# A change to a kernel

A Trainium2 kernel in raw Bass. Each change is traced through the code before it is run; then its result is given, and at the end why.

## The inputs

From the reference program:

~~~python
kernel_name = 'mk_xattn_seq_d1_seqx_r4_48f312'
~~~

The reference program's inputs, by name, type and shape:

~~~text
x: float32 [32, 256, 256]
ctx_1024: float32 [32, 77, 256]
mask_BxSxS2_bk0: bool [32, 256, 77]
L0_xattn_qn_w: float32 [256]
L0_xattn_qn_b: float32 [256]
L0_xattn_cn_w: float32 [256]
L0_xattn_cn_b: float32 [256]
L0_xattn_n2_w: float32 [256]
L0_xattn_n2_b: float32 [256]
L0_xattn_q_w: float32 [256, 256]
L0_xattn_kv_w: float32 [256, 512]
L0_xattn_proj_w: float32 [256, 256]
L0_xattn_proj_b: float32 [256]
L0_xattn_fc1_w: float32 [256, 1024]
L0_xattn_fc1_b: float32 [1024]
L0_xattn_fc2_w: float32 [1024, 256]
L0_xattn_fc2_b: float32 [256]
~~~

## The kernel

This version passes the check below. Parts that the changes do not touch are left out, as marked.

~~~python
import concourse.bass as bass
from concourse import mybir
from contextlib import ExitStack
def xattn_block(nc, x, ctx, mask, qn_w, qn_b, cn_w, cn_b, n2_w, n2_b, q_w, kv_w, proj_w, proj_b,
                fc1_w, fc1_b, fc2_w, fc2_b, out):
    F32 = mybir.dt.float32
    F32R = mybir.dt.float32r
    BF16 = mybir.dt.bfloat16
    ALU = mybir.AluOpType
    ACT = mybir.ActivationFunctionType
    X = mybir.AxisListType.X
    B, N, C = x.shape
    M = ctx.shape[1]
    HID = fc1_w.shape[1]
    H, D = 16, 16
    P = 128
# ... lines 17 to 19 left out
    NB = 2
    PAIRS = B // NB
    TT = NB * N // P
    KC = C // P
    HC = HID // P
    G = H * D // P
    HG = H // G
    UNITS = TT * G
    BG = NB * G
# ... lines 29 to 33 left out
    with es:
        def sb(name, shape, dt=F32):
            return es.enter_context(nc.sbuf_tensor(name, shape, dt))
        def sem(name):
            return es.enter_context(nc.semaphore(name))
        qw_hi, qw_lo = sb("qw_hi", [P, KC, C], F32R), sb("qw_lo", [P, KC, C], F32R)
        kvw_hi, kvw_lo = sb("kvw_hi", [P, KC, 2 * C], F32R), sb("kvw_lo", [P, KC, 2 * C], F32R)
        pw_hi, pw_lo = sb("pw_hi", [P, KC, C], F32R), sb("pw_lo", [P, KC, C], F32R)
        w1_hi, w1_lo = sb("w1_hi", [P, KC, HID], F32R), sb("w1_lo", [P, KC, HID], F32R)
        w2_hi, w2_lo = sb("w2_hi", [P, HC, C], F32R), sb("w2_lo", [P, HC, C], F32R)
        vecs = sb("vecs", [P, 6, KC])
        fc1b = sb("fc1b", [P, HC])
        bias = sb("bias", [P, 2 * G + HC])
        bv = sb("bv", [M, C])
        projb = sb("projb", [P, C])
        fc2b = sb("fc2b", [P, C])
# ... lines 50 to 53 left out
        neg_half = sb("neg_half", [P, TT + NB])
        eps = sb("eps", [P, TT + NB])
        NP = 4
        stage = sb("stage", [P, 6144])
        probs = [stage[:, u * HG * MP:(u + 1) * HG * MP].rearrange("p (h m) -> p h m", m=MP)
                 for u in range(NP)]
        flat = [p.rearrange("p h m -> p (h m)") for p in probs]
        o1 = NP * HG * MP
# ... lines 62 to 66 left out
        raw_at = [0, KC * C, 3 * KC * C, 4 * KC * C, 4 * KC * C + KC * HID]
        raw_q = stage[:, raw_at[0]:raw_at[1]].rearrange("p (k n) -> p k n", k=KC)
        raw_kv = stage[:, raw_at[1]:raw_at[2]].rearrange("p (k n) -> p k n", k=KC)
        raw_p = stage[:, raw_at[2]:raw_at[3]].rearrange("p (k n) -> p k n", k=KC)
        raw_w1 = stage[:, raw_at[3]:raw_at[4]].rearrange("p (k n) -> p k n", k=KC)
        raw_w2 = stage[:, raw_at[4]:6144].rearrange("p (k n) -> p k n", k=HC)
        xin = [sb(f"xin{k}", [P, TT, C]) for k in range(2)]
        x1 = [sb(f"x1_{k}", [P, TT, C]) for k in range(2)]
        ctxin = sb("ctxin", [M, NB, C])
        xn = sb("xn", [P, TT, C])
        cn = sb("cn", [M, NB, C])
        stats = sb("stats", [P, TT + NB, 6])
        moms = sb("moms", [P, TT + NB, 2])
        rstd = sb("rstd", [P, TT + NB])
        stats2 = sb("stats2", [P, TT, 6])
        moms2 = sb("moms2", [P, TT, 2])
        rstd2 = sb("rstd2", [P, TT])
        hn = xn
        xT_hi, xT_lo = sb("xT_hi", [P, KC, TN], F32R), sb("xT_lo", [P, KC, TN], F32R)
        hT_hi, hT_lo = sb("hT_hi", [P, KC, TN], F32R), sb("hT_lo", [P, KC, TN], F32R)
        cT_hi, cT_lo = sb("cT_hi", [P, KC, NB * M], F32R), sb("cT_lo", [P, KC, NB * M], F32R)
        q_hi, q_lo = sb("q_hi", [P, G, TN], F32R), sb("q_lo", [P, G, TN], F32R)
        k_hi = sb("k_hi", [P, G, NB, M])
        k_lo = sb("k_lo", [P, G, NB, M])
        kd_hi = sb("kd_hi", [P, BG, HG * M], F32R)
        kd_lo = sb("kd_lo", [P, BG, HG * M], F32R)
        v_rows = sb("v_rows", [MP, NB * C])
        v_rep = sb("v_rep", [P, BG, NM, D])
        vd = sb("vd", [P, BG, NM, HG * D])
        mask_u8 = sb("mask_u8", [P, TT, M], mask.dtype)
        mask_b = [sb(f"mask_b{k}", [P, TT, M], BF16) for k in range(2)]
        rmax = [sb(f"rmax{k}", [P, HG]) for k in range(2)]
        carrier = sb("carrier", [P, 1])
        rsum = sb("rsum", [P, HG])
        rinv = [sb(f"rinv{k}", [P, HG, D]) for k in range(NP)]
        rinvT = sb("rinvT", [P, N])
        o_f = sb("o_f", [P, N])
        oT_hi, oT_lo = sb("oT_hi", [P, G, TN], F32R), sb("oT_lo", [P, G, TN], F32R)
        g_hi, g_lo = sb("g_hi", [P, HC, TN], F32R), sb("g_lo", [P, HC, TN], F32R)
        v_dram = nc.dram_tensor("v_dram", [2, NB * H, MP, D], F32, kind="Internal").ap()
        S = [es.enter_context(nc.psum_tensor(f"S{k}", [P, 2, 512], F32)) for k in range(2)]
        T = es.enter_context(nc.psum_tensor("T", [P, 512], F32))
        Q = es.enter_context(nc.psum_tensor("Q", [P, 512], F32))
        F = [es.enter_context(nc.psum_tensor(f"F{k}", [P, 512], F32)) for k in range(2)]
        consts = sem("consts")
        w_loaded = sem("w_loaded")
        bias_mm = sem("bias_mm")
        w_hi_done = sem("w_hi_done")
        setup_done = sem("setup_done")
        x_loaded = sem("x_loaded")
        ctx_loaded = sem("ctx_loaded")
        mask_loaded = sem("mask_loaded")
        mask_ready = sem("mask_ready")
        stats_done = sem("stats_done")
        moms_done = sem("moms_done")
        rstd_step = sem("rstd_step")
        xn_done = sem("xn_done")
        cn_done = sem("cn_done")
        xb_done = sem("xb_done")
        cT_mm = sem("cT_mm")
        cT_hi_done = sem("cT_hi_done")
        cT_lo_done = sem("cT_lo_done")
        xT_mm = sem("xT_mm")
        xT_hi_done = sem("xT_hi_done")
        xT_lo_done = sem("xT_lo_done")
        k_mm = sem("k_mm")
        k_step = sem("k_step")
        kd_done = sem("kd_done")
        v_mm = sem("v_mm")
        v_rows_done = sem("v_rows_done")
        v_stored = sem("v_stored")
        v_gathered = sem("v_gathered")
        vd_done = sem("vd_done")
        q_mm = sem("q_mm")
        q_hi_done = sem("q_hi_done")
        q_lo_done = sem("q_lo_done")
        s_mm = sem("s_mm")
        max_done = sem("max_done")
        shifted = sem("shifted")
        exp_done = sem("exp_done")
        sum_done = sem("sum_done")
        rinv_done = sem("rinv_done")
        pT_mm = sem("pT_mm")
        pT_done = sem("pT_done")
        o_mm = sem("o_mm")
        rinvT_done = sem("rinvT_done")
        o_scaled = sem("o_scaled")
        o_hi_done = sem("o_hi_done")
        o_lo_done = sem("o_lo_done")
        proj_mm = sem("proj_mm")
        x1_done = sem("x1_done")
        stats2_done = sem("stats2_done")
        moms2_done = sem("moms2_done")
        rstd2_step = sem("rstd2_step")
        hn_done = sem("hn_done")
        x1b_done = sem("x1b_done")
        hT_mm = sem("hT_mm")
        hT_hi_done = sem("hT_hi_done")
        hT_lo_done = sem("hT_lo_done")
        f1_mm = sem("f1_mm")
        gelu_done = sem("gelu_done")
        g_hi_done = sem("g_hi_done")
        g_lo_done = sem("g_lo_done")
# ... lines 170 to 182 stand in the diff
            body(0, 0, False, True)
            body(1, 1, True, True)
            with eng.Fori(0, PAIRS // 2 - 2) as i:
                body(2 * i + 2, 0, True, True)
                body(2 * i + 3, 1, True, True)
            body(PAIRS - 2, 0, True, True)
            body(PAIRS - 1, 1, True, False)
        block = es.enter_context(nc.Block())
# ... lines 191 to 211 stand in the diff
                sp.dma_start(dst, src.rearrange("(k p) n -> p k n", p=P)).then_inc(w_loaded, 16)
            load_pair(0, 0)
            spread_v(0, 0)
            def body(j, par, mlp, prep):
                if prep:
                    load_pair(j + 1, 1 - par)
                    spread_v(j + 1, 1 - par)
                if mlp:
                    store(j - 1, 1 - par, 0)
                    store(j - 1, 1 - par, 1)
            pairs_of(sp, body)
            store(PAIRS - 1, 1, 0)
            store(PAIRS - 1, 1, 1)
            sp.wait_ge(y_stored, 32 * PAIRS)
            sp.wait_ge(v_stored, 16 * PAIRS)
        @block.gpsimd
        def _(pool):
            pool.memset(ident[:], 0.0).then_inc(consts, 1)
            pool.memset(head_of[:], 1.0).then_inc(consts, 1)
            pool.memset(chunk_head[:], 1.0).then_inc(consts, 1)
            pool.memset(neg_half[:], -0.5).then_inc(consts, 1)
            pool.memset(eps[:], EPS).then_inc(consts, 1)
            pool.memset(v_rows[:], 0.0).then_inc(consts, 1)
            pool.memset(moms[:], 1.0).then_inc(consts, 1)
            pool.wait_ge(consts, 7)
            pool.affine_select(out=ident[:], in_=ident[:], compare_op=ALU.not_equal, fill=1.0, base=0,
                               pattern=[[-1, P]], channel_multiplier=1).then_inc(consts, 1)
            pool.affine_select(out=head_of[:], in_=head_of[:], compare_op=ALU.is_ge, fill=0.0, base=0,
                               pattern=[[-D, HG]], channel_multiplier=1).then_inc(consts, 1)
            pool.affine_select(out=chunk_head[:], in_=chunk_head[:], compare_op=ALU.is_ge, fill=0.0, base=0,
                               pattern=[[P, NM], [-MP, HG]], channel_multiplier=1).then_inc(consts, 1)
            pool.wait_ge(consts, 10)
            pool.affine_select(out=head_of[:], in_=head_of[:], compare_op=ALU.is_ge, fill=0.0, base=D - 1,
                               pattern=[[D, HG]], channel_multiplier=-1).then_inc(consts, 1)
# ... lines 246 to 291 stand in the diff
            rstd_x(0)
            add_proj_b(0, 0)
            for bg in range(BG):
                spread_k(0, bg)
            for bg in range(BG):
                spread_v(0, bg)
            def body(j, par, mlp, prep):
                if mlp:
                    add_fc2_b(j - 1, 1 - par)
                if prep:
                    rstd_x(j + 1)
                low_o(j, 0)
                if prep:
                    add_proj_b(j + 1, 1 - par)
                low_o(j, 1)
                if prep:
                    for bg in range(BG):
                        spread_k(j + 1, bg)
                    spread_v(j + 1, 0)
                low_o(j, 2)
                if prep:
                    spread_v(j + 1, 1)
                    spread_v(j + 1, 2)
                low_o(j, 3)
                rstd_h(j)
                if prep:
                    spread_v(j + 1, 3)
            pairs_of(pool, body)
            add_fc2_b(PAIRS - 1, 1)
        @block.scalar
        def _(act):
            for k, v in enumerate((qn_w, qn_b, cn_w, cn_b, n2_w, n2_b)):
                act.dma_start(vecs[:, k], v.rearrange("(k p) -> p k", p=P), allow_slow_non_contiguous=True).then_inc(w_loaded, 16)
            act.dma_start(fc1b[:], fc1_b.rearrange("(k p) -> p k", p=P), allow_slow_non_contiguous=True).then_inc(w_loaded, 16)
            act.dma_start(projb[:], proj_b.unsqueeze(0).to_broadcast([P, C])).then_inc(w_loaded, 16)
            act.dma_start(fc2b[:], fc2_b.unsqueeze(0).to_broadcast([P, C])).then_inc(w_loaded, 16)
            act.wait_ge(w_loaded, 14 * 16)
            for hi, raw, nw in ((qw_hi, raw_q, 0), (kvw_hi, raw_kv, 2), (w1_hi, raw_w1, 4)):
                for k in range(KC):
                    act.activation(hi[:, k], raw[:, k], ACT.Copy, scale=vecs[:, nw, k:k + 1]).then_inc(w_hi_done, 1)
# ... lines 332 to 371 stand in the diff
            act.wait_ge(setup_done, SETUP)
            cT_high(0)
            xT_high(0, 0)
            xT_high(0, 1)
            q_high(0, 0)
            q_high(0, 1)
            def body(j, par, mlp, prep):
                for u in range(4):
                    exp(j, u)
                for s in range(3):
                    pT_copy(j, 0, s)
                rinvT_copy(j, 0)
                if mlp:
# ... lines 385 to 421 left out
                pT_copy(j, 3, 0)
                if mlp:
                    gelu(j - 1, 7)
                pT_copy(j, 3, 1)
                pT_copy(j, 3, 2)
                rinvT_copy(j, 3)
            pairs_of(act, body)
            hT_high(PAIRS - 1, 0)
            hT_high(PAIRS - 1, 1)
            for k in range(HC):
                gelu(PAIRS - 1, k)
        @block.vector
        def _(dve):
# ... lines 435 to 553 stand in the diff
            dve.tensor_copy(ident_bf[:], ident[:]).then_inc(setup_done, 1)
            dve.wait_ge(bias_mm, 2)
            dve.tensor_copy(bias[:, 0:2 * G], F[0][:, 0:2 * G]).then_inc(setup_done, 1)
            dve.tensor_tensor(bias[:, 2 * G:], F[0][:, 2 * G:2 * G + HC], fc1b[:], ALU.add).then_inc(setup_done, 1)
            dve.tensor_copy(bv[:], F[1][0:M, 0:C]).then_inc(setup_done, 1)
            done = 0
            for hi, lo, raw, nw in ((qw_hi, qw_lo, raw_q, 0), (kvw_hi, kvw_lo, raw_kv, 2), (w1_hi, w1_lo, raw_w1, 4)):
                for k in range(KC):
                    done += 1
                    dve.wait_ge(w_hi_done, done)
                    dve.scalar_tensor_tensor(out=lo[:, k], in0=raw[:, k], scalar=vecs[:, nw, k:k + 1],
                                             in1=hi[:, k].bitcast(F32), op0=ALU.mult, op1=ALU.subtract).then_inc(setup_done, 1)
            for hi, lo, raw in ((pw_hi, pw_lo, raw_p), (w2_hi, w2_lo, raw_w2)):
                done += 1
                dve.wait_ge(w_hi_done, done)
                low(lo[:], raw, hi[:]).then_inc(setup_done, 1)
            dve.wait_ge(setup_done, SETUP - NP)
            for u in range(NP):
# ... lines 572 to 656 left out
            hT_low(PAIRS - 1, 0)
            hT_low(PAIRS - 1, 1)
            for k in range(HC):
                g_low(PAIRS - 1, k)
            add_x1(PAIRS - 1, 1, 0)
            add_x1(PAIRS - 1, 1, 1)
        @block.tensor
        def _(pe):
            def product(dst, terms, inc=None):
                n = 0
                for (a_hi, a_lo), (b_hi, b_lo) in terms:
                    for a, b in ((a_hi, b_hi), (a_hi, b_lo), (a_lo, b_hi)):
                        last = pe.matmul(dst, a, b, start=(n == 0), stop=(n == 3 * len(terms) - 1))
# ... lines 670 to 688 stand in the diff
                                   [((kvw_hi[:, k, cols], kvw_lo[:, k, cols]), (cT_hi[:, k], cT_lo[:, k])) for k in range(KC)])
                last.then_inc(k_mm, 1)
            def v_proj(j):
                for b in range(NB):
                    rows = slice(b * M, (b + 1) * M)
                    last = product(Q[0:M, b * C:(b + 1) * C],
# ... lines 695 to 701 stand in the diff
            def scores(j, par, u):
# ... lines 703 to 712 stand in the diff
                    pe.matmul(dst.rearrange("p (h m) -> p h m", m=M), ident_bf[:],
                              mask_b[par][:, 2 * b + t].unsqueeze(1).to_broadcast([P, HG // 2, M]), start=True, stop=False)
                    pe.matmul(dst, q_hi[:, g, tok], kd_hi[:, bg, cols], start=False, stop=False)
                    pe.matmul(dst, q_hi[:, g, tok], kd_lo[:, bg, cols], start=False, stop=False)
# ... lines 717 to 762 stand in the diff
                if t % 2:
                    last.then_inc(f2_mm, 1)
            pe.wait_ge(w_loaded, 14 * 16)
            n = 0
            for raw, nb, cnt in ((raw_q, 1, G), (raw_kv, 3, G), (raw_w1, 5, HC)):
                for m in range(cnt):
                    for k in range(KC):
                        last = pe.matmul(F[0][:, n:n + 1], raw[:, k, m * P:(m + 1) * P], vecs[:, nb, k:k + 1],
                                         start=(k == 0), stop=(k == KC - 1))
                    n += 1
            last.then_inc(bias_mm, 1)
            for k in range(KC):
                last = pe.matmul(F[1][0:M, 0:C], vecs[:, 3, k:k + 1].to_broadcast([P, M]), raw_kv[:, k, C:],
                                 start=(k == 0), stop=(k == KC - 1))
# ... lines 777 to 795 stand in the diff
                scores(j, par, 2)
# ... lines 797 to 803 stand in the diff
                    hT(j - 1, 1)
                pT(j, 1, 0)
# ... lines 806 to 847 stand in the diff
                if mlp:
                    fc1(j - 1, 4)
                pT(j, 2, 1)
                if mlp:
# ... lines 852 to 858 stand in the diff
                pT(j, 3, 0)
                if mlp:
                    fc1(j - 1, 7)
                pT(j, 3, 1)
# ... lines 863 to 874 stand in the diff
            pairs_of(pe, body)
            last_pair = PAIRS - 1
            hT(last_pair, 0)
            hT(last_pair, 1)
            for k in range(HC):
                fc1(last_pair, k)
            for t in range(TT):
                fc2(last_pair, t)
CONSTS = 12
SETUP = 1 + 3 + 8 + 4
_INS = ['x', 'ctx_1024', 'mask_BxSxS2_bk0', 'L0_xattn_qn_w', 'L0_xattn_qn_b', 'L0_xattn_cn_w', 'L0_xattn_cn_b',
        'L0_xattn_n2_w', 'L0_xattn_n2_b', 'L0_xattn_q_w', 'L0_xattn_kv_w', 'L0_xattn_proj_w', 'L0_xattn_proj_b',
# ... lines 887 to 903 left out
~~~

## The check

Each version is built for the chip and then run in the instruction-level simulator with its race detector on. The run must end, and the outputs must be finite and agree with the reference within bounds. A version can fail by a data race, a semaphore race, a deadlock, NaN or inf, wrong values, a read of memory that it has not written, or a refusal by the build. The simulator fills memory that was never written with NaN and refuses most reads of bytes that still belong to an earlier tile.

## Change 1, to the kernel above

~~~diff
--- before.py
+++ after.py
@@ -170,13 +170,8 @@
         f2_mm = sem("f2_mm")
         y_done = sem("y_done")
         y_stored = sem("y_stored")
-        def wait(eng, s, n):
-            if not isinstance(n, int) or n > 0:
-                eng.wait_ge(s, n)
-        def wait_alone(sp, s, n):
-            if not isinstance(n, int):
-                sp.wait_ge(w_loaded, 16)
-            wait(sp, s, n)
+        def least(n):
+            return max(n, 0) if isinstance(n, int) else n
         def min_pair(j):
             return min(j, PAIRS) if isinstance(j, int) else j
         def pairs_of(eng, body):
@@ -191,21 +186,25 @@
         @block.sync
         def _(sp):
             def load_pair(j, par):
-                wait_alone(sp, x1_done, 2 * (j - 1))
+                sp.wait_ge(w_loaded, 16)
+                sp.wait_ge(x1_done, least(2 * (j - 1)))
                 sp.dma_start(xin[par][:], x.rearrange("b (t p) c -> p (b t) c", p=P)[:, bass.ts(j, TT), :]).then_inc(x_loaded, 16)
-                wait_alone(sp, cn_done, NB * j)
+                sp.wait_ge(w_loaded, 16)
+                sp.wait_ge(cn_done, NB * j)
                 sp.dma_start(ctxin[:], ctx.rearrange("b m c -> m b c")[:, bass.ts(j, NB), :]).then_inc(ctx_loaded, 16)
-                wait_alone(sp, mask_ready, j)
+                sp.wait_ge(w_loaded, 16)
+                sp.wait_ge(mask_ready, j)
                 sp.dma_start(mask_u8[:], mask.rearrange("b (t p) m -> p (b t) m", p=P)[:, bass.ts(j, TT), :]).then_inc(mask_loaded, 16)
             def spread_v(j, par):
-                wait(sp, v_rows_done, j + 1)
+                sp.wait_ge(v_rows_done, j + 1)
                 sp.dma_start(v_dram[par].rearrange("x m d -> m x d"), v_rows[:].rearrange("m (x d) -> m x d", d=D)).then_inc(v_stored, 16)
-                wait(sp, v_stored, 16 * (j + 1))
-                wait(sp, vd_done, BG * j)
+                sp.wait_ge(v_stored, 16 * (j + 1))
+                sp.wait_ge(vd_done, BG * j)
                 sp.dma_start(v_rep[:], v_dram[par].rearrange("(g h) m d -> g (h m) d", h=HG)
                              .rearrange("g (c p) d -> p g c d", p=P)).then_inc(v_gathered, 16)
             def store(j, par, half):
-                wait_alone(sp, y_done, 2 * j + half + 1)
+                sp.wait_ge(w_loaded, 16)
+                sp.wait_ge(y_done, 2 * j + half + 1)
                 dst = out.rearrange("b (t p) c -> p (b t) c", p=P)
                 sp.dma_start(dst[:, bass.ds(j * TT + half * 2, 2), :], x1[par][:, 2 * half:2 * half + 2]).then_inc(y_stored, 16)
             for k, (dst, src) in enumerate(((raw_q, q_w), (raw_kv, kv_w), (raw_w1, fc1_w), (raw_p, proj_w), (raw_w2, fc2_w))):
@@ -246,46 +245,47 @@
             pool.affine_select(out=chunk_head[:], in_=chunk_head[:], compare_op=ALU.is_ge, fill=0.0, base=MP - 1,
                                pattern=[[-P, NM], [MP, HG]], channel_multiplier=-1).then_inc(consts, 1)
             pool.wait_ge(consts, CONSTS)
-            def rstd_of(var, dst, step, done, need, n):
-                wait(pool, *need)
-                pool.tensor_tensor(dst, var, eps[:, 0:n], ALU.add).then_inc(step, 1)
-                wait(pool, step, done + 1)
-                pool.tensor_tensor(dst, dst, neg_half[:, 0:n], ALU.pow).then_inc(step, 1)
             def rstd_x(j):
-                wait(pool, xn_done, TT * j)
-                wait(pool, cn_done, NB * j)
-                rstd_of(moms[:, :, 1], rstd[:], rstd_step, 2 * j, (moms_done, (TT + NB) * (j + 1)), TT + NB)
+                pool.wait_ge(xn_done, TT * j)
+                pool.wait_ge(cn_done, NB * j)
+                pool.wait_ge(moms_done, (TT + NB) * (j + 1))
+                pool.tensor_tensor(rstd[:], moms[:, :, 1], eps[:], ALU.add).then_inc(rstd_step, 1)
+                pool.wait_ge(rstd_step, 2 * j + 1)
+                pool.tensor_tensor(rstd[:], rstd[:], neg_half[:], ALU.pow).then_inc(rstd_step, 1)
             def rstd_h(j):
-                wait(pool, hn_done, TT * j)
-                rstd_of(moms2[:, :, 1], rstd2[:], rstd2_step, 2 * j, (moms2_done, TT * (j + 1)), TT)
+                pool.wait_ge(hn_done, TT * j)
+                pool.wait_ge(moms2_done, TT * (j + 1))
+                pool.tensor_tensor(rstd2[:], moms2[:, :, 1], eps[:, 0:TT], ALU.add).then_inc(rstd2_step, 1)
+                pool.wait_ge(rstd2_step, 2 * j + 1)
+                pool.tensor_tensor(rstd2[:], rstd2[:], neg_half[:, 0:TT], ALU.pow).then_inc(rstd2_step, 1)
             def add_proj_b(j, par):
-                wait(pool, xn_done, TT * (j + 1))
+                pool.wait_ge(xn_done, TT * (j + 1))
                 pool.tensor_tensor(xin[par][:], xin[par][:], projb[:].unsqueeze(1).to_broadcast([P, TT, C]),
                                    ALU.add).then_inc(xb_done, 1)
             def add_fc2_b(j, par):
-                wait(pool, hn_done, TT * (j + 1))
+                pool.wait_ge(hn_done, TT * (j + 1))
                 pool.tensor_tensor(x1[par][:], x1[par][:], fc2b[:].unsqueeze(1).to_broadcast([P, TT, C]),
                                    ALU.add).then_inc(x1b_done, 1)
             def spread_k(j, bg):
                 b, g = divmod(bg, G)
-                wait(pool, k_step, (G + 2) * (j + 1))
-                wait(pool, s_mm, UNITS * (j - 1) + 2 * bg + 2)
+                pool.wait_ge(k_step, (G + 2) * (j + 1))
+                pool.wait_ge(s_mm, least(UNITS * (j - 1) + 2 * bg + 2))
                 for part, src in ((kd_hi, k_hi), (kd_lo, k_lo)):
                     pool.tensor_tensor(part[:, bg].rearrange("p (h m) -> p h m", m=M),
                                        src[:, g, b].unsqueeze(1).to_broadcast([P, HG, M]),
                                        head_of[:].unsqueeze(2).to_broadcast([P, HG, M]), ALU.mult).then_inc(kd_done, 1)
             def spread_v(j, bg):
-                wait(pool, v_gathered, 16 * (j + 1))
-                wait(pool, o_mm, BG * (j - 1) + bg + 1)
+                pool.wait_ge(v_gathered, 16 * (j + 1))
+                pool.wait_ge(o_mm, least(BG * (j - 1) + bg + 1))
                 pool.tensor_tensor(vd[:, bg].rearrange("p c (h d) -> p c h d", d=D),
                                    v_rep[:, bg].unsqueeze(2).to_broadcast([P, NM, HG, D]),
                                    chunk_head[:].unsqueeze(3).to_broadcast([P, NM, HG, D]),
                                    ALU.mult).then_inc(vd_done, 1)
             def low_o(j, bg):
                 b, g = divmod(bg, G)
-                wait(pool, o_scaled, BG * j + bg + 1)
-                wait(pool, o_hi_done, BG * j + bg + 1)
-                wait(pool, proj_mm, 2 * (j - 1) + b + 1)
+                pool.wait_ge(o_scaled, BG * j + bg + 1)
+                pool.wait_ge(o_hi_done, BG * j + bg + 1)
+                pool.wait_ge(proj_mm, least(2 * (j - 1) + b + 1))
                 cols = slice(b * N, (b + 1) * N)
                 pool.tensor_tensor(oT_lo[:, g, cols], o_f[:], oT_hi[:, g, cols].bitcast(F32),
                                    ALU.subtract).then_inc(o_lo_done, 1)
@@ -332,40 +332,40 @@
             act.activation(pw_hi[:], raw_p, ACT.Copy).then_inc(w_hi_done, 1)
             act.activation(w2_hi[:], raw_w2, ACT.Copy).then_inc(w_hi_done, 1)
             def cT_high(j):
-                wait(act, cT_mm, j + 1)
-                wait(act, v_mm, j)
+                act.wait_ge(cT_mm, j + 1)
+                act.wait_ge(v_mm, j)
                 act.activation(cT_hi[:].rearrange("p k (b m) -> p k b m", m=M),
                                Q[:, 0:KC * NB * MP].rearrange("p (k b m) -> p k b m", k=KC, m=MP)[:, :, :, 0:M],
                                ACT.Copy).then_inc(cT_hi_done, 1)
             def xT_high(j, k):
-                wait(act, xT_mm, KC * j + k + 1)
-                wait(act, q_mm, G * j)
+                act.wait_ge(xT_mm, KC * j + k + 1)
+                act.wait_ge(q_mm, G * j)
                 act.activation(xT_hi[:, k], Q[:], ACT.Copy).then_inc(xT_hi_done, 1)
             def q_high(j, g):
-                wait(act, q_mm, G * j + g + 1)
-                wait(act, s_mm, UNITS * (j - 1) + 6 + 2 * g)
+                act.wait_ge(q_mm, G * j + g + 1)
+                act.wait_ge(s_mm, least(UNITS * (j - 1) + 6 + 2 * g))
                 act.activation(q_hi[:, g], Q[:], ACT.Identity, bias=bias[:, g:g + 1]).then_inc(q_hi_done, 1)
             def exp(j, u):
-                wait(act, shifted, UNITS * j + u + 1)
+                act.wait_ge(shifted, UNITS * j + u + 1)
                 act.activation(probs[u % NP][:, :, 0:M], probs[u % NP][:, :, 0:M], ACT.Exp, scale=SCALE).then_inc(exp_done, 1)
             def pT_copy(j, bg, s):
                 n = 1 if s == 2 else 2
-                wait(act, pT_mm, 3 * (BG * j + bg) + s + 1)
-                wait(act, o_mm, BG * j + bg - 1)
+                act.wait_ge(pT_mm, 3 * (BG * j + bg) + s + 1)
+                act.wait_ge(o_mm, least(BG * j + bg - 1))
                 act.activation(probsT[bg % 2][:, 2 * s:2 * s + n], T[:, 0:n * N].rearrange("p (c n) -> p c n", n=N),
                                ACT.Copy).then_inc(pT_done, 1)
             def rinvT_copy(j, bg):
-                wait(act, o_mm, BG * j + bg + 1)
-                wait(act, o_scaled, BG * j + bg)
+                act.wait_ge(o_mm, BG * j + bg + 1)
+                act.wait_ge(o_scaled, BG * j + bg)
                 act.activation(rinvT[:], Q[:, N:2 * N], ACT.Copy).then_inc(rinvT_done, 1)
             def hT_high(j, k):
-                wait(act, hT_mm, KC * j + k + 1)
-                wait(act, f1_mm, HC * j)
+                act.wait_ge(hT_mm, KC * j + k + 1)
+                act.wait_ge(f1_mm, HC * j)
                 act.activation(hT_hi[:, k], F[k][:], ACT.Copy).then_inc(hT_hi_done, 1)
             def gelu(j, k):
-                wait(act, f1_mm, HC * j + k + 1)
-                wait(act, g_lo_done, HC * j + max(k - 1, 0))
-                wait(act, f2_mm, 2 * j)
+                act.wait_ge(f1_mm, HC * j + k + 1)
+                act.wait_ge(g_lo_done, least(HC * j + max(k - 1, 0)))
+                act.wait_ge(f2_mm, 2 * j)
                 b1 = bias[:, 2 * G + k:2 * G + k + 1]
                 act.activation(g_f[k % 2][:], F[k % 2][:], ACT.Gelu, bias=b1).then_inc(gelu_done, 1)
                 act.activation(g_hi[:, k], F[k % 2][:], ACT.Gelu, bias=b1).then_inc(g_hi_done, 1)
@@ -435,119 +435,119 @@
             def low(dst, src, hi):
                 return dve.tensor_tensor(dst, src, hi.bitcast(F32), ALU.subtract)
             def ln_stats(j, par):
-                wait(dve, rstd_step, 2 * j)
-                wait(dve, x_loaded, 16 * (j + 1))
+                dve.wait_ge(rstd_step, 2 * j)
+                dve.wait_ge(x_loaded, 16 * (j + 1))
                 for t in range(TT):
                     dve.bn_stats(stats[:, t], xin[par][:, t]).then_inc(stats_done, 1)
-                wait(dve, ctx_loaded, 16 * (j + 1))
+                dve.wait_ge(ctx_loaded, 16 * (j + 1))
                 for b in range(NB):
                     dve.bn_stats(stats[0:M, TT + b], ctxin[:, b]).then_inc(stats_done, 1)
             def ln_moments(j):
-                wait(dve, stats_done, (TT + NB) * (j + 1))
+                dve.wait_ge(stats_done, (TT + NB) * (j + 1))
                 dve.memset(carrier[:], 0.0)
                 for t in range(TT):
                     dve.bn_aggr(moms[:, t], stats[:, t]).then_inc(moms_done, 1)
                 for b in range(NB):
                     dve.bn_aggr(moms[0:M, TT + b], stats[0:M, TT + b]).then_inc(moms_done, 1)
             def normalise(j, par):
-                wait(dve, rstd_step, 2 * (j + 1))
-                wait(dve, cT_mm, j)
+                dve.wait_ge(rstd_step, 2 * (j + 1))
+                dve.wait_ge(cT_mm, j)
                 for b in range(NB):
                     dve.tensor_scalar(cn[:, b], ctxin[:, b], moms[0:M, TT + b, 0:1], rstd[0:M, TT + b:TT + b + 1],
                                       ALU.subtract, ALU.mult).then_inc(cn_done, 1)
-                wait(dve, hT_mm, KC * (j - 1))
+                dve.wait_ge(hT_mm, least(KC * (j - 1)))
                 for t in range(TT):
                     dve.tensor_scalar(xn[:, t], xin[par][:, t], moms[:, t, 0:1], rstd[:, t:t + 1],
                                       ALU.subtract, ALU.mult).then_inc(xn_done, 1)
             def mask_bias(j, par):
-                wait(dve, mask_loaded, 16 * (j + 1))
-                wait(dve, s_mm, UNITS * (j - 1))
+                dve.wait_ge(mask_loaded, 16 * (j + 1))
+                dve.wait_ge(s_mm, least(UNITS * (j - 1)))
                 dve.tensor_scalar(mask_b[par][:], mask_u8[:], MASKED, None, ALU.mult).then_inc(mask_ready, 1)
             def cT_low(j):
-                wait(dve, cT_hi_done, j + 1)
+                dve.wait_ge(cT_hi_done, j + 1)
                 low(cT_lo[:].rearrange("p k (b m) -> p k b m", m=M),
                     Q[:, 0:KC * NB * MP].rearrange("p (k b m) -> p k b m", k=KC, m=MP)[:, :, :, 0:M],
                     cT_hi[:].rearrange("p k (b m) -> p k b m", m=M)).then_inc(cT_lo_done, 1)
             def xT_low(j, k):
-                wait(dve, xT_hi_done, KC * j + k + 1)
+                dve.wait_ge(xT_hi_done, KC * j + k + 1)
                 low(xT_lo[:, k], Q[:], xT_hi[:, k]).then_inc(xT_lo_done, 1)
             def k_split(j):
-                wait(dve, k_mm, j + 1)
-                wait(dve, kd_done, 2 * BG * j)
+                dve.wait_ge(k_mm, j + 1)
+                dve.wait_ge(kd_done, 2 * BG * j)
                 for g in range(G):
                     dve.tensor_scalar(k_lo[:, g].rearrange("p b m -> p (b m)"), Q[:, g * NB * M:(g + 1) * NB * M],
                                       bias[:, G + g:G + g + 1], None, ALU.add).then_inc(k_step, 1)
-                wait(dve, k_step, (G + 2) * j + G)
+                dve.wait_ge(k_step, (G + 2) * j + G)
                 dve.tensor_copy(k_hi[:].bitcast(F32R), k_lo[:]).then_inc(k_step, 1)
-                wait(dve, k_step, (G + 2) * j + G + 1)
+                dve.wait_ge(k_step, (G + 2) * j + G + 1)
                 dve.tensor_tensor(k_lo[:], k_lo[:], k_hi[:], ALU.subtract).then_inc(k_step, 1)
             def v_evacuate(j):
-                wait(dve, v_mm, j + 1)
-                wait(dve, v_stored, 16 * j)
+                dve.wait_ge(v_mm, j + 1)
+                dve.wait_ge(v_stored, 16 * j)
                 dve.tensor_tensor(v_rows[0:M].rearrange("p (b c) -> p b c", c=C), Q[0:M, :].rearrange("p (b c) -> p b c", c=C),
                                   bv[:].unsqueeze(1).to_broadcast([M, NB, C]), ALU.add).then_inc(v_rows_done, 1)
             def q_low(j, g):
-                wait(dve, q_hi_done, G * j + g + 1)
+                dve.wait_ge(q_hi_done, G * j + g + 1)
                 dve.scalar_tensor_tensor(out=q_lo[:, g], in0=Q[:], scalar=bias[:, g:g + 1],
                                          in1=q_hi[:, g].bitcast(F32), op0=ALU.add, op1=ALU.subtract).then_inc(q_lo_done, 1)
             def shift(j, u):
                 sc = S[u % 2][:, :, 0:HM].rearrange("p a (h m) -> p a h m", m=M)
                 mx = rmax[u % 2][:].rearrange("p (a h) -> p a h", a=2)
-                wait(dve, s_mm, UNITS * j + u + 1)
-                wait(dve, shifted, UNITS * j + u - 1)
+                dve.wait_ge(s_mm, UNITS * j + u + 1)
+                dve.wait_ge(shifted, least(UNITS * j + u - 1))
                 dve.tensor_reduce(mx, sc, X, ALU.max).then_inc(max_done, 1)
-                wait(dve, max_done, UNITS * j + u + 1)
-                wait(dve, pT_mm, 3 * (BG * j + (u - NP) // 2 + 1))
+                dve.wait_ge(max_done, UNITS * j + u + 1)
+                dve.wait_ge(pT_mm, least(3 * (BG * j + (u - NP) // 2 + 1)))
                 dve.tensor_tensor(probs[u % NP][:, :, 0:M].rearrange("p (a h) m -> p a h m", a=2), sc,
                                   mx.unsqueeze(3).to_broadcast([P, 2, HG // 2, M]), ALU.subtract).then_inc(shifted, 1)
             def row_sum(j, u):
-                wait(dve, exp_done, UNITS * j + u + 1)
-                wait(dve, rinv_done, UNITS * j + u)
+                dve.wait_ge(exp_done, UNITS * j + u + 1)
+                dve.wait_ge(rinv_done, UNITS * j + u)
                 dve.tensor_reduce(rsum[:], probs[u % NP][:, :, 0:M], X, ALU.add).then_inc(sum_done, 1)
-                wait(dve, sum_done, 2 * (UNITS * j + u) + 1)
-                wait(dve, o_mm, BG * j + (u - NP) // 2 + 1)
+                dve.wait_ge(sum_done, 2 * (UNITS * j + u) + 1)
+                dve.wait_ge(o_mm, least(BG * j + (u - NP) // 2 + 1))
                 dve.reciprocal(rsum[:], rsum[:]).then_inc(sum_done, 1)
-                wait(dve, sum_done, 2 * (UNITS * j + u + 1))
+                dve.wait_ge(sum_done, 2 * (UNITS * j + u + 1))
                 dve.tensor_copy(rinv[u % NP][:], rsum[:].unsqueeze(2).to_broadcast([P, HG, D])).then_inc(rinv_done, 1)
             def o_scale(j, bg):
-                wait(dve, rinvT_done, BG * j + bg + 1)
+                dve.wait_ge(rinvT_done, BG * j + bg + 1)
                 b, g = divmod(bg, G)
-                wait(dve, proj_mm, 2 * (j - 1) + b + 1)
+                dve.wait_ge(proj_mm, least(2 * (j - 1) + b + 1))
                 dve.tensor_tensor(oT_hi[:, g, b * N:(b + 1) * N], Q[:, 0:N], rinvT[:], ALU.mult).then_inc(o_hi_done, 1)
-                wait(dve, o_lo_done, BG * j + bg)
+                dve.wait_ge(o_lo_done, BG * j + bg)
                 dve.tensor_tensor(o_f[:], Q[:, 0:N], rinvT[:], ALU.mult).then_inc(o_scaled, 1)
             def add_x(j, par, half):
-                wait(dve, proj_mm, 2 * j + half + 1)
-                wait(dve, xb_done, j + 1)
-                wait(dve, y_stored, 32 * (j - 1))
+                dve.wait_ge(proj_mm, 2 * j + half + 1)
+                dve.wait_ge(xb_done, j + 1)
+                dve.wait_ge(y_stored, least(32 * (j - 1)))
                 dve.tensor_tensor(x1[par][:, 2 * half:2 * half + 2], Q[:].rearrange("p (t c) -> p t c", c=C),
                                   xin[par][:, 2 * half:2 * half + 2], ALU.add).then_inc(x1_done, 1)
             def h_stats(j, par, half):
-                wait(dve, x1_done, 2 * j + half + 1)
-                wait(dve, rstd2_step, 2 * j)
+                dve.wait_ge(x1_done, 2 * j + half + 1)
+                dve.wait_ge(rstd2_step, 2 * j)
                 for t in (2 * half, 2 * half + 1):
                     dve.bn_stats(stats2[:, t], x1[par][:, t]).then_inc(stats2_done, 1)
             def h_moments(j):
-                wait(dve, stats2_done, TT * (j + 1))
+                dve.wait_ge(stats2_done, TT * (j + 1))
                 dve.memset(carrier[:], 0.0)
                 for t in range(TT):
                     dve.bn_aggr(moms2[:, t], stats2[:, t]).then_inc(moms2_done, 1)
             def h_normalise(j, par):
-                wait(dve, rstd2_step, 2 * (j + 1))
-                wait(dve, xT_mm, KC * min_pair(j + 2))
+                dve.wait_ge(rstd2_step, 2 * (j + 1))
+                dve.wait_ge(xT_mm, KC * min_pair(j + 2))
                 for t in range(TT):
                     dve.tensor_scalar(hn[:, t], x1[par][:, t], moms2[:, t, 0:1], rstd2[:, t:t + 1],
                                       ALU.subtract, ALU.mult).then_inc(hn_done, 1)
             def hT_low(j, k):
-                wait(dve, hT_hi_done, KC * j + k + 1)
+                dve.wait_ge(hT_hi_done, KC * j + k + 1)
                 low(hT_lo[:, k], F[k][:], hT_hi[:, k]).then_inc(hT_lo_done, 1)
             def g_low(j, k):
-                wait(dve, gelu_done, HC * j + k + 1)
-                wait(dve, g_hi_done, HC * j + k + 1)
+                dve.wait_ge(gelu_done, HC * j + k + 1)
+                dve.wait_ge(g_hi_done, HC * j + k + 1)
                 low(g_lo[:, k], g_f[k % 2][:], g_hi[:, k]).then_inc(g_lo_done, 1)
             def add_x1(j, par, half):
-                wait(dve, f2_mm, 2 * j + half + 1)
-                wait(dve, x1b_done, j + 1)
+                dve.wait_ge(f2_mm, 2 * j + half + 1)
+                dve.wait_ge(x1b_done, j + 1)
                 dve.tensor_tensor(x1[par][:, 2 * half:2 * half + 2], F[half][:].rearrange("p (t c) -> p t c", c=C),
                                   x1[par][:, 2 * half:2 * half + 2], ALU.add).then_inc(y_done, 1)
             dve.wait_ge(consts, CONSTS)
@@ -670,19 +670,19 @@
                         n += 1
                 return last
             def cT(j):
-                wait(pe, cn_done, NB * (j + 1))
+                pe.wait_ge(cn_done, NB * (j + 1))
                 for k in range(KC):
                     for b in range(NB):
                         at = (k * NB + b) * MP
                         last = pe.transpose(Q[:, at:at + M], cn[:, b, k * P:(k + 1) * P], ident[0:M, 0:M])
                 last.then_inc(cT_mm, 1)
             def xT(j, k):
-                wait(pe, xn_done, TT * (j + 1))
+                pe.wait_ge(xn_done, TT * (j + 1))
                 for t in range(TT):
                     last = pe.transpose(Q[:, t * P:(t + 1) * P], xn[:, t, k * P:(k + 1) * P], ident[:])
                 last.then_inc(xT_mm, 1)
             def k_proj(j):
-                wait(pe, cT_lo_done, j + 1)
+                pe.wait_ge(cT_lo_done, j + 1)
                 for g in range(G):
                     cols = slice(g * P, (g + 1) * P)
                     last = product(Q[:, g * NB * M:(g + 1) * NB * M],
@@ -695,7 +695,7 @@
                                    [((cT_hi[:, k, rows], cT_lo[:, k, rows]), (kvw_hi[:, k, C:], kvw_lo[:, k, C:])) for k in range(KC)])
                 last.then_inc(v_mm, 1)
             def q_proj(j, g):
-                wait(pe, xT_lo_done, KC * (j + 1))
+                pe.wait_ge(xT_lo_done, KC * (j + 1))
                 cols = slice(g * P, (g + 1) * P)
                 product(Q[:], [((qw_hi[:, k, cols], qw_lo[:, k, cols]), (xT_hi[:, k], xT_lo[:, k]))
                                for k in range(KC)]).then_inc(q_mm, 1)
@@ -703,10 +703,10 @@
                 bg, t = divmod(u, 2)
                 b, g = divmod(bg, G)
                 tok = slice((2 * b + t) * P, (2 * b + t + 1) * P)
-                wait(pe, q_lo_done, G * j + g + 1)
-                wait(pe, kd_done, 2 * (BG * j + bg + 1))
-                wait(pe, mask_ready, j + 1)
-                wait(pe, shifted, UNITS * j + u - 1)
+                pe.wait_ge(q_lo_done, G * j + g + 1)
+                pe.wait_ge(kd_done, 2 * (BG * j + bg + 1))
+                pe.wait_ge(mask_ready, j + 1)
+                pe.wait_ge(shifted, least(UNITS * j + u - 1))
                 for a in range(2):
                     dst = S[u % 2][:, a, 0:HM]
                     cols = slice(a * HM, (a + 1) * HM)
@@ -717,46 +717,46 @@
                     last = pe.matmul(dst, q_lo[:, g, tok], kd_hi[:, bg, cols], start=False, stop=True)
                 last.then_inc(s_mm, 1)
             def pT(j, bg, s):
-                wait(pe, exp_done, UNITS * j + 2 * bg + 2)
-                wait(pe, pT_done, 3 * (BG * j + bg) + s)
+                pe.wait_ge(exp_done, UNITS * j + 2 * bg + 2)
+                pe.wait_ge(pT_done, 3 * (BG * j + bg) + s)
                 for c in range(2 * s, min(2 * s + 2, NM)):
                     for t in range(2):
                         at = (c % 2) * N + t * P
                         last = pe.transpose(T[:, at:at + P], flat[(2 * bg + t) % NP][:, c * P:(c + 1) * P], ident[:])
                 last.then_inc(pT_mm, 1)
             def attend(j, bg):
-                wait(pe, rinv_done, UNITS * j + 2 * bg + 2)
+                pe.wait_ge(rinv_done, UNITS * j + 2 * bg + 2)
                 for t in range(2):
                     pe.transpose(Q[:, N + t * P:N + (t + 1) * P],
                                  rinv[(2 * bg + t) % NP][:].rearrange("p h d -> p (h d)"), ident[:])
-                wait(pe, vd_done, BG * j + bg + 1)
-                wait(pe, pT_done, 3 * (BG * j + bg) + 3)
+                pe.wait_ge(vd_done, BG * j + bg + 1)
+                pe.wait_ge(pT_done, 3 * (BG * j + bg) + 3)
                 for c in range(NM):
                     last = pe.matmul(Q[:, 0:N], vd[:, bg, c], probsT[bg % 2][:, c], start=(c == 0), stop=(c == NM - 1))
                 last.then_inc(o_mm, 1)
             def project(j, half):
-                wait(pe, o_lo_done, BG * j + 2 * half + 2)
+                pe.wait_ge(o_lo_done, BG * j + 2 * half + 2)
                 for t in (2 * half, 2 * half + 1):
                     tok = slice(t * P, (t + 1) * P)
                     last = product(Q[:, (t % 2) * C:(t % 2 + 1) * C],
                                    [((oT_hi[:, g, tok], oT_lo[:, g, tok]), (pw_hi[:, g], pw_lo[:, g])) for g in range(G)])
                 last.then_inc(proj_mm, 1)
             def hT(j, k):
-                wait(pe, hn_done, TT * (j + 1))
-                wait(pe, y_done, 2 * j)
+                pe.wait_ge(hn_done, TT * (j + 1))
+                pe.wait_ge(y_done, 2 * j)
                 for t in range(TT):
                     last = pe.transpose(F[k][:, t * P:(t + 1) * P], hn[:, t, k * P:(k + 1) * P], ident[:])
                 last.then_inc(hT_mm, 1)
             def fc1(j, k):
-                wait(pe, hT_lo_done, KC * (j + 1))
+                pe.wait_ge(hT_lo_done, KC * (j + 1))
                 if k >= 2:
-                    wait(pe, g_hi_done, HC * j + k - 1)
+                    pe.wait_ge(g_hi_done, least(HC * j + k - 1))
                 cols = slice(k * P, (k + 1) * P)
                 product(F[k % 2][:], [((w1_hi[:, c, cols], w1_lo[:, c, cols]), (hT_hi[:, c], hT_lo[:, c]))
                                       for c in range(KC)]).then_inc(f1_mm, 1)
             def fc2(j, t):
-                wait(pe, g_hi_done, HC * j + 7 + t // 2)
-                wait(pe, g_lo_done, HC * (j + 1))
+                pe.wait_ge(g_hi_done, HC * j + 7 + t // 2)
+                pe.wait_ge(g_lo_done, HC * (j + 1))
                 tok = slice(t * P, (t + 1) * P)
                 last = product(F[t // 2][:, (t % 2) * C:(t % 2 + 1) * C],
                                [((g_hi[:, k, tok], g_lo[:, k, tok]), (w2_hi[:, k], w2_lo[:, k])) for k in range(HC)])
@@ -777,19 +777,19 @@
             last.then_inc(bias_mm, 1)
             pe.wait_ge(setup_done, SETUP)
             cT(0)
-            wait(pe, cT_lo_done, 1)
+            pe.wait_ge(cT_lo_done, 1)
             xT(0, 0)
-            wait(pe, xT_lo_done, 1)
+            pe.wait_ge(xT_lo_done, 1)
             k_proj(0)
-            wait(pe, k_step, G)
+            pe.wait_ge(k_step, G)
             xT(0, 1)
-            wait(pe, xT_lo_done, 2)
+            pe.wait_ge(xT_lo_done, 2)
             v_proj(0)
-            wait(pe, v_rows_done, 1)
+            pe.wait_ge(v_rows_done, 1)
             q_proj(0, 0)
-            wait(pe, q_lo_done, 1)
+            pe.wait_ge(q_lo_done, 1)
             q_proj(0, 1)
-            wait(pe, q_lo_done, 2)
+            pe.wait_ge(q_lo_done, 2)
             def body(j, par, mlp, prep):
                 scores(j, par, 0)
                 scores(j, par, 1)
@@ -797,7 +797,7 @@
                 scores(j, par, 3)
                 for s in range(3):
                     pT(j, 0, s)
-                wait(pe, x1_done, 2 * j)
+                pe.wait_ge(x1_done, 2 * j)
                 attend(j, 0)
                 if mlp:
                     hT(j - 1, 0)
@@ -806,42 +806,42 @@
                 if mlp:
                     fc1(j - 1, 0)
                 pT(j, 1, 1)
-                wait(pe, o_scaled, BG * j + 1)
+                pe.wait_ge(o_scaled, BG * j + 1)
                 if prep:
                     cT(j + 1)
                 if mlp:
                     fc1(j - 1, 1)
                 pT(j, 1, 2)
                 if prep:
-                    wait(pe, cT_lo_done, j + 2)
+                    pe.wait_ge(cT_lo_done, j + 2)
                 attend(j, 1)
                 if prep:
-                    wait(pe, o_scaled, BG * j + 2)
+                    pe.wait_ge(o_scaled, BG * j + 2)
                     xT(j + 1, 0)
                 if mlp:
                     fc1(j - 1, 2)
                 if prep:
-                    wait(pe, xT_lo_done, KC * (j + 1) + 1)
+                    pe.wait_ge(xT_lo_done, KC * (j + 1) + 1)
                     k_proj(j + 1)
                 if mlp:
                     fc1(j - 1, 3)
                 if prep:
-                    wait(pe, k_step, (G + 2) * (j + 1) + G)
+                    pe.wait_ge(k_step, (G + 2) * (j + 1) + G)
                     xT(j + 1, 1)
                 scores(j, par, 4)
                 if prep:
-                    wait(pe, xT_lo_done, KC * (j + 2))
+                    pe.wait_ge(xT_lo_done, KC * (j + 2))
                     v_proj(j + 1)
                 scores(j, par, 5)
                 if prep:
-                    wait(pe, v_rows_done, j + 2)
+                    pe.wait_ge(v_rows_done, j + 2)
                     q_proj(j + 1, 0)
-                    wait(pe, q_lo_done, G * (j + 1) + 1)
-                wait(pe, o_scaled, BG * j + 2)
+                    pe.wait_ge(q_lo_done, G * (j + 1) + 1)
+                pe.wait_ge(o_scaled, BG * j + 2)
                 project(j, 0)
                 scores(j, par, 6)
                 scores(j, par, 7)
-                wait(pe, x1_done, 2 * j + 1)
+                pe.wait_ge(x1_done, 2 * j + 1)
                 if prep:
                     q_proj(j + 1, 1)
                 pT(j, 2, 0)
@@ -852,7 +852,7 @@
                     fc1(j - 1, 5)
                 pT(j, 2, 2)
                 if prep:
-                    wait(pe, q_lo_done, G * (j + 2))
+                    pe.wait_ge(q_lo_done, G * (j + 2))
                 attend(j, 2)
                 if mlp:
                     fc1(j - 1, 6)
@@ -863,12 +863,12 @@
                 if mlp:
                     fc2(j - 1, 0)
                 pT(j, 3, 2)
-                wait(pe, o_scaled, BG * j + 3)
+                pe.wait_ge(o_scaled, BG * j + 3)
                 attend(j, 3)
                 if mlp:
                     fc2(j - 1, 1)
                     fc2(j - 1, 2)
-                wait(pe, o_scaled, BG * j + 4)
+                pe.wait_ge(o_scaled, BG * j + 4)
                 project(j, 1)
                 if mlp:
                     fc2(j - 1, 3)
~~~

### Trace

1. Hunks in the diff's order.
 - Helpers: `wait` (skips an int n <= 0) and `wait_alone` (adds `sp.wait_ge(w_loaded, 16)` only where n is not an int) go; `least` clamps ints at 0.
 - Sync: `load_pair`, `spread_v`, `store`. Semaphores x1_done, cn_done, mask_ready, v_rows_done, v_stored, vd_done, y_done, and w_loaded, whose wait becomes unconditional.
 - Pool: `rstd_of` is inlined into `rstd_x` and `rstd_h` (rstd, rstd2, eps, neg_half); the other waits are respelled.
 - Scalar, vector and tensor closures: `wait(e, s, n)` becomes `e.wait_ge(s, n)`, with `least` where n can be negative.
 - Tensor setup and body: the same respelling, PSUM Q, S, T, F unchanged.

2. Can a wait now receive a negative count? At j=0: `2 * (j - 1)` = -2, in `least`. `UNITS * (j - 1) + 2 * bg + 2` in `least`. `BG * (j - 1) + bg + 1`, `2 * (j - 1) + b + 1`, `UNITS*(j-1) + 6 + 2*g`, `BG*j + bg - 1`, `KC*(j-1)`, `UNITS*j + u - 1`, `32*(j-1)`: all in `least`. In `shift`, u=0, NP=4: (0-4)//2+1 = -1, times 3 is -3, clamped to 0. In `row_sum`: -2+1 = -1, clamped. `fc1` runs with k >= 2, so HC*j+k-1 >= 1. The bare ones (`TT * j`, `NB * j`, `2 * j`, `BG * j + bg`, `16 * j`) are never below 0. Nothing negative reaches `wait_ge`.

3. Is a wait for 0 a trouble? A count of 0 is met by any semaphore value at once, so such a wait orders nothing and blocks nothing. `wait_ge(sem, i*32)` with i = 0 is the ordinary form of a memcpy loop. The places where the old helper emitted nothing now emit a wait that is true from the start.

4. Loop trips. In `Fori`, j is `2 * i + 2` or `2 * i + 3`, not an int; the old `wait` issued `wait_ge` there and `least` returns n unchanged. The smallest is j=2 at i=0, so j-1 = 1 and the counts are positive once more, for example UNITS*1 or 32*1. The peeled last pairs have int j large enough that the clamp does nothing. Counts match the old ones on every trip.

5. Pool inlining. `rstd_of` had `done = 2 * j`, waiting `done + 1`; now `2 * j + 1`. `eps[:, 0:n]` with n = TT+NB is the whole `eps[:]`, shape [P, TT + NB]; `rstd_h` keeps `0:TT`. The order of waits (xn_done, cn_done, moms_done; hn_done, moms2_done) is preserved. Same instructions, same increments.

6. Sync, first trip. The queue first runs five `sp.dma_start(dst, ...).then_inc(w_loaded, 16)`, then `load_pair(0, 0)`. Old code there: `wait_alone(sp, x1_done, -2)` with an int emits nothing, and cn_done 0 and mask_ready 0 emit nothing; x, ctx and mask loads simply issue. New code: `sp.wait_ge(w_loaded, 16)` right behind the five starts.

7. Which increments can meet that wait? w_loaded receives 16 from each of five loads on sync and from nine on scalar: six of `vecs`, then fc1b, projb and fc2b. That is 14 loads, as `act.wait_ge(w_loaded, 14 * 16)` confirms: 224. Nothing between these starts waits on anything, so up to 14 are in flight together. The Trainium skill's DMA page says that completion is not FIFO per issuing engine, and that two DMAs in flight on one semaphore can fill each other's counts, so 16 may be raw_q's increment, that of a `vecs` row, or a mixture of partial +1 writes. The wait at 16 is therefore met by different increments on different schedules.

8. Does a line order it? The scalar and tensor waits are for 224, the whole total, which only one set of increments can reach. The sync wait has no earlier wait on its own queue: `spread_v(0, 0)`, whose `v_rows_done` 1 comes after the setup that waits for 224, stands after `load_pair(0, 0)`. So the three w_loaded waits of the first `load_pair` all run without that ordering.

9. Do the later w_loaded waits share this? `load_pair(1, 1)` and every `store` follow `spread_v(0, 0)`. Its `v_rows_done` needs `v_proj(0)`, which runs after `pe.wait_ge(w_loaded, 14 * 16)`. By then all 14 increments have landed and 16 is met for good. In the old code this held for every w_loaded wait, because only the register-valued trips had one.

10. Does the loose wait harm data? x, ctx and mask loads write `xin[0]`, `ctxin` and `mask_u8`, none of them a target of the weight loads, and their readers wait on x_loaded, ctx_loaded and mask_loaded. Values would not change, whichever increment arrives first. Nor is there a hang: no weight load waits for anything on sync after it, so w_loaded passes 16. What remains is the ambiguity itself.

11. Do other respelled waits have the same form? Those on stats_done, s_mm, g_lo_done and the like count one engine's increments. x_loaded, ctx_loaded, mask_loaded and v_gathered each have one load per pair. y_stored has two stores per pair, but its counts are the old ones. Zero waits have no increment to depend on. Only w_loaded at 16 is new in kind.

12. Weighing: arithmetic, clamping and inlining are equivalent. The one new behaviour is the wait for 16 out of 224 in the first `load_pair`, with unordered increments from two queues. It stands there on every schedule and is met before any compute. The forecast is a semaphore race; the remaining doubt is whether the detector objects to a wait on which no data rests.

Verdict before the run: it fails with a semaphore race (chance of passing: 30 in 100).

### Result

The version failed with a semaphore race.

~~~text
SemaphoreRace: SP (I-58) waits for semaphore $101 w_loaded >= 16, which can be met by SP (I-52) (incremented it to 16) and also by Activation (I-736) (incremented it to 160): on hardware the wait may pass after either.
~~~

## Trying a fix

Steps 6 to 8 found this: SP (I-52) making `w_loaded` 16 and Activation (I-736) making it 160 are both among the fourteen unordered increments that can meet SP's (I-58) wait for 16. A repair needs the whole total, 14 * 16, at all four SP waits on `w_loaded`.

~~~diff
--- before.py
+++ after.py
@@ -187,11 +187,11 @@
         def _(sp):
             def load_pair(j, par):
-                sp.wait_ge(w_loaded, 16)
+                sp.wait_ge(w_loaded, 14 * 16)
                 sp.wait_ge(x1_done, least(2 * (j - 1)))
                 sp.dma_start(xin[par][:], x.rearrange("b (t p) c -> p (b t) c", p=P)[:, bass.ts(j, TT), :]).then_inc(x_loaded, 16)
-                sp.wait_ge(w_loaded, 16)
+                sp.wait_ge(w_loaded, 14 * 16)
                 sp.wait_ge(cn_done, NB * j)
                 sp.dma_start(ctxin[:], ctx.rearrange("b m c -> m b c")[:, bass.ts(j, NB), :]).then_inc(ctx_loaded, 16)
-                sp.wait_ge(w_loaded, 16)
+                sp.wait_ge(w_loaded, 14 * 16)
                 sp.wait_ge(mask_ready, j)
                 sp.dma_start(mask_u8[:], mask.rearrange("b (t p) m -> p (b t) m", p=P)[:, bass.ts(j, TT), :]).then_inc(mask_loaded, 16)
@@ -204,5 +204,5 @@
                              .rearrange("g (c p) d -> p g c d", p=P)).then_inc(v_gathered, 16)
             def store(j, par, half):
-                sp.wait_ge(w_loaded, 16)
+                sp.wait_ge(w_loaded, 14 * 16)
                 sp.wait_ge(y_done, 2 * j + half + 1)
                 dst = out.rearrange("b (t p) c -> p (b t) c", p=P)
~~~

At 224 the wait needs all fourteen increments, so no subset can meet it, as with the scalar and tensor waits that already pass. The new risk is a deadlock, since the first x load now waits for the weights; but the five SP and nine scalar starts stand before any wait on their queues. The remaining doubt is a second race among the respelled waits, hidden by the first message; their counts match the old ones. Chance of passing: 93 in 100.

The patched version passed the check.

The check reports no race once SP waits for 224; the patched version was not run on a chip. The patch cures the ambiguous wait but adds more order than needed: the first x, ctx and mask loads no longer overlap the weight loads. "A repair needs the whole total, 14 * 16, at all four SP waits" overstates: after the first such wait the semaphore is already full. No run left the other three of these waits at 16.

## Why change 1 failed

The rule comes from the message: a wait must not be able to pass after either of two different increments that nothing orders.

In the kernel before the change `wait_alone` emitted this wait only for a count that was not an int, inside `Fori`. By then `spread_v(0, 0)` had waited on `v_rows_done`, so the semaphore was full.

A chip's data would not be harmed by the printed lines. Only the checker objects.

The trace in hindsight. The forecast was right. Steps 6 to 8 decided it, and they hold. The remark in step 12 that the wait is met before any compute goes too far, since Pool's memsets at the start wait for nothing and are not ordered against it. The failed run settles the doubt left in step 12: the detector does object to a wait on which no data rests. Steps 9 and 11 are consistent with both runs, since the patched version passed with the other respelled waits untouched. The message does not say which of the three first waits I-58 is; the first is likely. No second fault showed.

To carry over. When a conditional wait is made unconditional, find the earliest point where it now executes and check whether increments that nothing orders, from loads on one queue or on several, can meet it there. That is so when the wait asks for less than their full total and nothing before it on its own queue has already ordered them before it.
